# A change to a kernel

A Trainium2 kernel in raw Bass for eight cores. Each change is traced through the code before it is run; then its result is given, and at the end why.

## The inputs

From the reference program:

~~~python
kernel_name = 'mk_xattn_ffn_d4_seqx_r8_05b3f1'
~~~

The reference program's inputs, by name, type and shape, before any split over the cores:

~~~text
x: float32 [4, 256, 256]
ctx_2048: float32 [4, 256, 256]
itok_BxS_0_1023: int32 [4, 256]
itok_BxS_13_99985: int32 [4, 256]
mask_BxS2_bk0: bool [4, 256]
L0_ffn_w1: float32 [704, 256]
L0_ffn_w2: float32 [256, 704]
L0_ffn_w3: float32 [704, 256]
L1_ffn_router_w: float32 [8, 256]
L1_ffn_w1: float32 [8, 352, 256]
L1_ffn_w2: float32 [8, 256, 176]
L2_xattn_W_kvc: float32 [256, 64]
L2_xattn_W_dq: float32 [256, 96]
L2_xattn_W_uq: float32 [96, 2048]
L2_xattn_W_qr: float32 [96, 1024]
L2_xattn_W_uk: float32 [64, 2048]
L2_xattn_W_kr: float32 [64, 64]
L2_xattn_W_uv: float32 [64, 2048]
L2_xattn_W_o: float32 [2048, 256]
L2_ffn_gate_weight: float32 [32, 256]
L2_ffn_gate_up_proj: float32 [32, 192, 256]
L2_ffn_down_proj: float32 [32, 256, 96]
L3_ffn_Wq: float32 [256, 256]
L3_ffn_Wk: float32 [256, 256]
L3_ffn_Wv: float32 [256, 256]
L3_ffn_Wo: float32 [256, 256]
L3_ffn_w_ln1: float32 [256]
L3_ffn_w_ln2: float32 [256]
L3_ffn_Wr: float32 [8, 256]
L3_ffn_Wg: float32 [8, 512, 256]
L3_ffn_Wu: float32 [8, 512, 256]
L3_ffn_Wd: float32 [8, 256, 512]
~~~

## The kernel

This version passes the check below. Parts that the changes do not touch are left out, as marked.

~~~python
from contextlib import ExitStack
import numpy as np
import concourse.bass as bass
from concourse import mybir
F32 = mybir.dt.float32
BF16 = mybir.dt.bfloat16
F32R = mybir.dt.float32r
I32 = mybir.dt.int32
U8 = mybir.dt.uint8
ALU = mybir.AluOpType
ACT = mybir.ActivationFunctionType
AX = mybir.AxisListType
NCORES = 8
P = 128
B, S, D = 4, 256, 256
T = S
NT = T // P
# ... lines 18 to 35 left out
QUADS = NT * H2 // 4
QUADS3 = H3 // 4
MOES = {"moe1": dict(E=8, F=176, same=False), "moe2": dict(E=32, F=96, same=False), "moe3": dict(E=4, F=256, same=True)}
first = 0
for m in MOES.values():
    m["N"] = m["E"] * m["F"] // P
    m["first"] = first
    first += m["N"]
REST1 = MOES["moe1"]["F"] - P
ORDER1 = [e * (P + REST1) + f for some in (range(P), range(P, P + REST1)) for e in range(MOES["moe1"]["E"]) for f in some]
PIECES = 3
CHUNKS = first
RAW = 8
GATE_SLOTS = 3
DOWN_SLOTS = 10
GU_BANKS = 4
KEPT = 12
CB_BANKS = (4, 5, 6)
Y_FROM = 5
SHARE_FROM = 4
LEAD = {"moe1": 4, "moe2": 6, "moe3": 3}
LOADED_FIRST = RAW + 6
# ... lines 58 to 64 stand in the diff
XN_ALL = {n: i + (1 if n == "moe4" else NT) for n, i in XN_TILES.items()}
TURNED = {n: i for i, n in enumerate(n for n in NORMED if n not in ("fp8", "ffn0"))}
MOVED = {n: i for i, n in enumerate(n for n in TURNED if n != "moe3")}
MIXED = {n: i for i, n in enumerate((*MOES, "moe4"))}
WEIGHED = {n: i for i, n in enumerate(("moe3", "moe1", "moe2", "moe4"))}
CWT_BANK = {"moe3": 3, "moe1": 6, "moe2": 6}
PAIRED = {"moe1": 0}
PAIRED["moe2"] = PAIRED["moe1"] + -(-MOES["moe1"]["N"] // 2)
PAIRED["moe3"] = PAIRED["moe2"] + -(-MOES["moe2"]["N"] // 2)
SAVED = {n: i for i, n in enumerate(("attn1", "moe1", "attn2", "moe2", "moe3", "ln3"))}
IDLE = {"context": (6, 8), "ffn0": (6, 18), "turn0": (7, 6), "attn1": (1, 5), "moe1": (1, 6), "attn2": (3, 11), "moe2": (3, 11), "moe3": (3, 11), "attn3": (3, 17),
        "moe4": (3, 9)}
ROUTED = {n: i for i, n in enumerate(("moe1", "moe2", "moe4"))}
FILLS = {0: (("own", 4, 4), ("own", 5, 5)), 1: (("rope", 2, 7),), 2: (("own", 6, 7),), 3: (("own", 7, 7),), 4: (("rope", 3, 7),)}
FIRST_FILLS = (("own", 0, 4), ("rope", 0, 7), ("own", 1, 5), ("own", 2, 2), ("own", 3, 3), ("rope", 1, 6))
ALL_FILLS = FIRST_FILLS + tuple(f for i in sorted(FILLS) for f in FILLS[i])
ACT_FILLS = (("own", 2, 2), ("own", 3, 3))
DVE_FILLS = tuple(f for f in ALL_FILLS if f not in ACT_FILLS)
def fills_read(f):
    return DVE_FILLS.index(f) + 1
def chunk_moe(n):
    for name, m in MOES.items():
# ... lines 87 to 94 left out
        self.eng, self.sem, self.n = eng, sem, 0
# ... lines 96 to 100 left out
def build(nc, a, out):
    ctx = ExitStack()
    with ctx:
# ... lines 104 to 106 left out
        def sem(name):
            if name not in sems:
                sems[name] = ctx.enter_context(nc.semaphore(name))
            return sems[name]
        def arena(name, size, whole_dt=F32):
            whole = sb(name, [P, size // 4], whole_dt)
            end = [0]
            def piece(shape, dt=whole_dt, at=None):
                n = int(np.prod(shape[1:])) * mybir.dt.size(dt) // 4
                end[0] = end[0] if at is None else at // 4
                v = whole[0:shape[0], end[0]:end[0] + n]
                end[0] += n
                assert end[0] * 4 <= size, (name, end[0] * 4)
                v = v if dt == whole_dt else v.bitcast(dt)
                dims = [f"d{j}" for j in range(len(shape) - 1)]
                return v if len(dims) == 1 else v.rearrange(
                    f"p ({' '.join(dims)}) -> p {' '.join(dims)}", **dict(zip(dims, shape[1:])))
            return piece
        ps = ctx.enter_context(nc.psum_tensor("ps", [P, 8, 512], F32))
# ... lines 126 to 132 left out
        xnT = sb("xnT", [P, KD, T])
        x_hi, x_lo = (sb(n, [P, KD, T], F32R) for n in ("x_hi", "x_lo"))
# ... lines 135 to 140 left out
        rounding = sb("rounding", [P, 2])
        ones16 = sb("ones16", [1, P], BF16)
        zero16 = sb("zero16", [P, 512], BF16)
        ctxT = sb("ctxT", [P, KD, S])
        ctxTf = ctxT[:, :, :].rearrange("p k s -> p (k s)")
        ctx_sb = sb("ctx_sb", [P, KD, D])
        big = arena("big", 64 * 1024)
        w1T, w3T = (big([P, KD * F0]) for _ in range(2))
        w2T = big([FC0, NC0 * D])
        w1q, w3q = (big([P, KD, F0], BF16) for _ in range(2))
        w2q = big([FC0, NC0, D], BF16)
        WuqT, WukT, WuvT = big([P, H2, QC]), big([P, H2, KVC]), big([P, H2, KVC])
        Wo2 = big([P, H2, D])
        Wqr = big([QC, H2, R2])
        qs = [[big([P, 2, S], at=0 if j == 0 and p == 0 else None) for p in range(2)] for j in range(4)]
        E = [big([P, 4, S]) for _ in range(4)]
        ET = [big([P, 8, P]) for _ in range(2)]
        oT = [big([P, 8, P]) for _ in range(NT)]
        Wq3, Wk3 = (big([P, KD, H3 * HP3]) for _ in range(2))
        Wv3 = big([P, KD, D])
        Wo3 = big([P, QUADS3, D])
# ... lines 162 to 168 stand in the diff
        absolute = rounded([P, NC0 * D], at=0)
        q_hi, q_lo = rounded([P, 4, 2, S], at=0), rounded([P, 4, 2, S])
        small = arena("small", 16 * 1024)
        xq, xqT = small([P, NT, D], BF16), small([P, KD, T], BF16)
        ctxq = small([P, KD, S], BF16)
        ctxqf = ctxq.rearrange("p k s -> p (k s)")
        sg0, h0_first = small([P, 2, F0H]), small([P, 2, F0H])
        hq = [small([P, F0], BF16) for _ in range(NT)]
# ... lines 177 to 184 stand in the diff
        UNIT = KD * 512 + 2 * D
        units = [big([P, UNIT], at=4 * 1024), big([P, UNIT]), big([P, UNIT], at=40 * 1024)]
        early = len(units)
        units += [raw[:, 2 * j:2 * j + 2, :].rearrange("p r n -> p (r n)") for j in range(RAW // 2)]
        before_attn3 = len(units)
# ... lines 190 to 195 stand in the diff
        cwT, cwT3 = sb("cwT", [P, T], BF16), sb("cwT3", [P, T], BF16)
        amc, amx = (sb(n, [P, NT * KD]) for n in ("amc", "amx"))
        ds, qs8 = (sb(n, [P, 2, NT * KD]) for n in ("ds", "qs8"))
        dsx, dsw, qsx, qsw = ds[:, 0, :], ds[:, 1, :], qs8[:, 0, :], qs8[:, 1, :]
        amc_top, amc_diag = sb("amc_top", [4, 1]), sb("amc_diag", [4, 4])
        sxw = sb("sxw", [P, NT, KD, 2])
        wsum, wmean, wscale = (sb(n, [P, 3]) for n in ("wsum", "wmean", "wscale"))
        amr, deq, qsc, gsc, usc = (sb(n, [P, NT]) for n in ("amr", "deq", "qsc", "gsc", "usc"))
        amh, qsh, dqh = (sb(n, [P, NT]) for n in ("amh", "qsh", "dqh"))
        mask_words = sb("mask_words", [P, S // 4], I32)
        mask_all = mask_words[:, :].bitcast(U8)
        maskneg = sb("maskneg", [1, S], BF16)
        valid = sb("valid", [P, 1])
        mx1, es1, rs1 = (sb(n, [P, NT]) for n in ("mx1", "es1", "rs1"))
        logit, left = (sb(n, [P, NT, 48]) for n in ("logit", "left"))
        top, pick = (sb(n, [P, NT, 8]) for n in ("top", "pick"))
        rt = sb("rt", [P, NT])
        prob_ps, rest_ps = (ps[:, 7, at:at + 64].rearrange("p (t e) -> p t e", t=NT) for at in (64, 128))
        renorm_ps, sums_ps, out_ps = (ps[:, 7, at:at + NT * 8].rearrange("p (t e) -> p t e", t=NT) for at in (192, 224, 256))
        going_on = sb("going_on", [P, NT * 8])
        inv_ps = ps[:, 7, 288:288 + NT]
        prob, cw = sb("prob", [P, NT, 32]), sb("cw", [P, NT, 32])
# ... lines 218 to 222 left out
        absorbed = arena("absorbed", 12 * 1024)
        Aq, Aqr = absorbed([QC, H2, P]), absorbed([QC, H2, R2])
        owners2 = absorbed([P, 32, MOES["moe2"]["F"]], BF16, at=0)
# ... lines 226 to 263 left out
        def turned_cw(name):
            return bank16(CWT_BANK[name])[:, 2 * T:3 * T]
        def weighed(name, c):
            return ps[:, CB_BANKS[c // 2 % 3], c % 2 * T:(c % 2 + 1) * T]
# ... lines 268 to 273 left out
        def unit_parts(u):
            w = units[u % len(units)]
            return (w[:, 0:KD * 512].rearrange("p (k f) -> p k f", k=KD),
                    w[:, KD * 512:UNIT].rearrange("p (j d) -> p j d", j=2))
        block = ctx.enter_context(nc.Block())
        @block.sync
        def _(sp):
            def load(dst, name, sm):
                sp.dma_start(dst, a[name]).then_inc(sem(sm), 16)
# ... lines 283 to 289 left out
            sp.dma_start(mask_words[:, :], a["mask"].partition_broadcast(P).rearrange("p o t -> p (o t)")
# ... lines 291 to 305 left out
            def load_chunk(n):
                name, c = chunk_moe(n)
                if n >= RAW:
                    sp.wait_ge(sem("down_split"), n - RAW + 1)
                sp.dma_start(raw[:, n % RAW, 0:chunk_width(n)], a[f"{name}_w"][c]).then_inc(sem(f"raw{n % RAW}_loaded"), 16)
            for n in range(LOADED_FIRST):
                load_chunk(n)
            sp.wait_ge(sem("Aq_ready"), 2)
            sp.wait_ge(sem("Bo_ready"), 4)
            sp.wait_ge(sem("Aqr_ready"), 1)
            for dst, n in ((Wq3, "Wq3"), (Wk3, "Wk3"), (Wv3, "Wv3"), (Wo3, "Wo3")):
                load(dst, n, "attn3_loaded")
            for dst, n in ((wln1, "wln1"), (wln2, "wln2")):
                sp.dma_start(dst, a[n].partition_broadcast(P).rearrange("p o t -> p (o t)")).then_inc(sem("attn3_loaded"), 16)
            for n in range(LOADED_FIRST, CHUNKS):
                load_chunk(n)
            for u in range(UNITS):
                if u == 0:
                    sp.wait_ge(sem("attn2_y_ready"), QUADS)
                elif u == early:
                    sp.wait_ge(sem("down_split"), CHUNKS)
                elif u == before_attn3:
# ... lines 328 to 334 stand in the diff
        @block.gpsimd
        def _(pool):
            G = nc.gpsimd
            def inverse_root(name, to=rstd, n=NT):
                pool.wait_ge(sem("var_ready"), NORM[name] + 1)
                G.tensor_tensor(to[:, 0:n], rtmp[:, 0:n], neghalf[:, 0:n], ALU.pow).then_inc(sem("rstd_ready"), 1)
            def low_gate(n):
                width = gate_width(n)
                pool.wait_ge(sem("gate_hi_made"), n + 1)
                G.tensor_tensor(gate_lo[n % GATE_SLOTS][:, 0:width], raw[:, n % RAW, 0:width],
                                gate_hi[n % GATE_SLOTS][:, 0:width].bitcast(F32), ALU.subtract).then_inc(sem("gate_split"), 1)
            def low_down(n):
                pool.wait_ge(sem("down_hi_made"), n + 1)
                G.tensor_tensor(down_lo[n % DOWN_SLOTS], raw[:, n % RAW, gate_width(n):chunk_width(n)],
                                down_hi[n % DOWN_SLOTS].bitcast(F32), ALU.subtract).then_inc(sem("down_split"), 1)
            def first_low(n):
                for k in range(n, n + GATE_SLOTS):
                    low_gate(k)
                low_down(n)
            def low_parts(name, stop):
                m = MOES[name]
                for n in range(m["first"], m["first"] + m["N"]):
# ... lines 357 to 360 left out
            G.memset(neghalf[:, :], -0.5).then_inc(sem("filled"), 1)
            G.memset(wsum[:, :], 0.0).then_inc(sem("filled"), 1)
            G.memset(cw_parts[:, :, :], 0.0).then_inc(sem("filled"), 1)
            G.memset(mv[:, :, 2:3], LN_EPS).then_inc(sem("filled"), 1)
            G.memset(ones[:, :], 1.0).then_inc(sem("filled"), 1)
            G.memset(ones16[:, :], 1.0).then_inc(sem("filled"), 1)
            G.memset(zero16[:, :], 0.0).then_inc(sem("filled"), 1)
            G.memset(rounding[:, 0:1], ROUND)
            G.memset(rounding[:, 1:2], -ROUND).then_inc(sem("filled"), 1)
# ... lines 370 to 377 left out
            G.tensor_tensor(KT[:, :], KT[:, :], KT_sin, ALU.add).then_inc(sem("KT_ready"), 1)
            pool.wait_ge(sem("KT_hi_ready"), 1)
            G.tensor_tensor(KT_lo[:, :], KT[:, :], KT_hi[:, :].bitcast(F32), ALU.subtract).then_inc(sem("KT_split"), 1)
            inverse_root("attn2")
            for n, (_, j, _) in enumerate(ACT_FILLS):
                pool.wait_ge(sem("q_own_saved"), n + 1)
                q1 = qs[j][0][KVC:P, :, :]
                G.tensor_tensor(q1, q1, qcos[KVC:P, :].unsqueeze(1).to_broadcast([P - KVC, 2, S]), ALU.mult
                                ).then_inc(sem("q_own_turned"), 1)
            pool.wait_ge(sem("q_own_turned"), len(ACT_FILLS))
            for g in range(1, PAIRS // 2):
                pool.wait_ge(sem("q_fill_read"), fills_read(next(f for f in ALL_FILLS if f[:2] == ("rope", g))))
                for hp in (2 * g, 2 * g + 1):
                    q1, q2 = (q[KVC:P, :, :] for q in qs[hp % 4])
                    G.tensor_tensor(q1, q1, q2, ALU.add).then_inc(sem("q2_ready"), 1)
                pool.wait_ge(sem("q2_ready"), 2 * g + 2)
                for hp in (2 * g, 2 * g + 1):
                    pool.wait_ge(sem("q2_hi_ready"), hp + 1)
                    G.tensor_tensor(q_lo[:, hp % 4, :, :], qs[hp % 4][0], q_hi[:, hp % 4, :, :].bitcast(F32), ALU.subtract
                                    ).then_inc(sem("q2_split"), 1)
                pool.wait_ge(sem("q2_split"), 2 * g + 2)
            first_low(MOES["moe2"]["first"])
            inverse_root("moe2")
            low_parts("moe2", CHUNKS)
            inverse_root("moe3")
# ... lines 403 to 416 stand in the diff
            def high_gate(n):
                width = gate_width(n)
                act.wait_ge(sem(f"raw{n % RAW}_loaded"), 16 * (n // RAW + 1))
                if n >= GATE_SLOTS:
                    act.wait_ge(sem("gu_ready"), n - GATE_SLOTS + 1)
                A.copy(gate_hi[n % GATE_SLOTS][:, 0:width], raw[:, n % RAW, 0:width]).then_inc(sem("gate_hi_made"), 1)
            def high_down(n):
                if n >= DOWN_SLOTS:
                    act.wait_ge(sem("down_done"), n - DOWN_SLOTS + 1)
                A.copy(down_hi[n % DOWN_SLOTS], raw[:, n % RAW, gate_width(n):chunk_width(n)]).then_inc(sem("down_hi_made"), 1)
            def first_high(n):
                for k in range(n, n + GATE_SLOTS):
                    high_gate(k)
                high_down(n)
            def move_xnT(name, tiles=NT):
                act.wait_ge(sem("xn_turned"), KD * TURNED[name] + KD)
                A.copy(xnT[:, 1, 0:tiles * P], ps[:, 5, 0:tiles * P]).then_inc(sem("xnT_act"), 1)
            def save_x(name, tiles=NT):
                act.wait_ge(sem("xn_ready"), XN_ALL["attn3" if name == "ln3" else name])
                for t in range(tiles):
                    ins = A.copy(x[:, t, :], residual(name, t))
                ins.then_inc(sem("x_saved"), 1)
            def split_xT(name, tiles=NT):
                act.wait_ge(sem("xn_turned"), KD * TURNED[name] + KD)
                A.copy(x_hi[:, 1, 0:tiles * P], ps[:, 5, 0:tiles * P]).then_inc(sem("x_hi_act"), 1)
            def turn_back_cw(name):
                act.wait_ge(sem("cw_turned"), WEIGHED[name] + 1)
                A.copy(weights_row(name)[:, :], turned_cw(name)).then_inc(sem("cwT_made"), 1)
# ... lines 445 to 492 left out
            def move_Bo(q):
                act.wait_ge(sem("Bo_ready"), q + 1)
                A.copy(Bo[:, 2 * q:2 * q + 2, :].rearrange("p j d -> p (j d)"), ps[:, 2 + q % 2, :]).then_inc(sem("Bo_moved"), 1)
            for t in range(NT):
                act.wait_ge(sem("hq_turned"), 2 * t + 1)
                A.copy(hqT[t][:, 0:NC0 // 2, :].rearrange("p c t -> p (c t)"), bank16(4 * (1 - t))[0:FC0, 0:NC0 // 2 * P]
                       ).then_inc(sem("hqT_act"), 1)
            for t in range(NT):
                act.wait_ge(sem("Aq_ready"), t + 1)
                some = slice(t * H2 // 2, (t + 1) * H2 // 2)
                A.copy(Aq[:, some, 0:KVC], ps[0:QC, 6 + t, :].rearrange("p (h c) -> p h c", c=KVC)).then_inc(sem("Aq_moved"), 1)
# ... lines 504 to 508 left out
            A.copy(kvT[:, :], ps[0:KVC, 7, 0:S]).then_inc(sem("kvT_moved"), 1)
# ... lines 510 to 513 left out
            for t in range(NT):
                act.wait_ge(sem("e1_turned"), t + 1)
                A.copy(ET1[:, t, :], ps[:, t, S:2 * S]).then_inc(sem("et1_ready"), 1)
# ... lines 517 to 519 left out
            A.copy(kvc[:, :, :].rearrange("p t c -> p (t c)"), ps[:, 7, S:S + KD * KVC]).then_inc(sem("kvc_moved"), 1)
# ... lines 521 to 525 left out
            def moe_silu(name, stop=CHUNKS):
                m = MOES[name]
                side = 0 if m["same"] else 1
                for c in range(m["N"]):
# ... lines 530 to 532 left out
                    act.wait_ge(sem("gu_ready"), n + 1)
                    if c >= KEPT:
                        act.wait_ge(sem("h_made"), PAIRED[name] + (c - KEPT) // 2 + 1)
                    A.activation(kept_sg[:, c % KEPT, :], ps[:, bank, 0:T], ACT.Silu)
                    A.copy(kept_u[:, c % KEPT, :], ps[:, bank, side * T:(side + 1) * T]).then_inc(sem("sg_ready"), 1)
# ... lines 538 to 547 left out
            A.copy(KT_hi[:, :], KT[:, :]).then_inc(sem("KT_hi_ready"), 1)
# ... lines 549 to 551 left out
            A.copy(qcT[:, :], ps[0:QC, 7, 0:S]).then_inc(sem("latent_moved"), 1)
            def query_hi(g):
                for hp in (2 * g, 2 * g + 1):
# ... lines 555 to 557 left out
                    A.copy(q_hi[:, hp % 4, :, :], qs[hp % 4][0]).then_inc(sem("q2_hi_ready"), 1)
            def move_turned2(p):
                act.wait_ge(sem("attn_e_turned"), p + 1)
                if p >= 2:
                    act.wait_ge(sem("attn_o_done"), p - 1)
                half = slice(1, 2) if p >= SHARE_FROM else slice(0, 2)
                A.copy(ET[p % 2][:, 4 * half.start:8, :].rearrange("p j t -> p (j t)"),
                       ps[:, 4 + half.start:6, :].rearrange("p a n -> p (a n)")).then_inc(sem("attn_et_act"), 1)
            def query_hi_one(hp):
                act.wait_ge(sem("q2_ready"), hp + 1)
                A.copy(q_hi[:, hp, :, :], qs[hp][0]).then_inc(sem("q2_hi_ready"), 1)
            act.wait_ge(sem("down_done"), MOES["moe2"]["first"])
            query_hi_one(0)
            for f in ACT_FILLS:
                act.wait_ge(sem("q_filled"), ALL_FILLS.index(f) + 1)
                A.copy(qs[f[1]][0].rearrange("p h s -> p (h s)"), ps[:, f[2], :]).then_inc(sem("q_own_saved"), 1)
            query_hi_one(1)
            for i in range(QUADS + 3):
# ... lines 576 to 586 left out
                p = i - 3
                if 0 <= p < QUADS:
                    g, tt = p // 2, p % 2
                    act.wait_ge(sem("attn_o_done"), p + 1)
                    A.copy(oT[tt][:, 2 * g:2 * g + 2, :].rearrange("p j t -> p (j t)"), ps[:, 6, tt * T:(tt + 1) * T]
                           ).then_inc(sem("attn2_oT_ready"), 1)
                if i in (0, 2, 4):
                    query_hi(i // 2 + 1)
                if QUADS <= i + 1 < QUADS + GATE_SLOTS:
                    if i + 1 == QUADS:
                        act.wait_ge(sem("attn_s_ready"), QUADS)
                    high_gate(MOES["moe2"]["first"] + i + 1 - QUADS)
            m2 = MOES["moe2"]
            high_down(m2["first"])
            act.wait_ge(sem("q_filled"), len(ALL_FILLS))
            A.copy(owners2, owner[:, :].unsqueeze(2).to_broadcast([P, 32, MOES["moe2"]["F"]])).then_inc(sem("owners2_made"), 1)
            save_x("moe2")
            move_xnT("moe2")
            split_xT("moe2")
            route_exp("moe2", 32)
            moe_silu("moe2")
# ... lines 608 to 621 stand in the diff
            def move_keys(i):
                act.wait_ge(sem("attn3_q_moved"), i + 1)
                if i >= 2:
                    act.wait_ge(sem("attn_s_ready"), QUADS + i - 1)
                A.copy(k3[i % 2], ps[:, 6 + i % 2, P:P + S]).then_inc(sem("attn3_k_moved"), 1)
            def move_o3(p):
                act.wait_ge(sem("attn_o_done"), QUADS + p + 1)
                if p >= 2:
# ... lines 630 to 638 stand in the diff
                    hh = 4 * i + h
                    score = head_scores(i, h)
                    ins = A.activation(score, score, ACT.Exp, bias=nmx[:, i % 2, h:h + 1], scale=-1.0,
                                       accum_out=es3[:, hh:hh + 1])
                ins.then_inc(sem("attn_e_ready"), 1)
            def move_turned3(p):
                act.wait_ge(sem("attn_e_turned"), QUADS + p + 1)
                if p >= 2:
                    act.wait_ge(sem("attn_o_done"), QUADS + p - 1)
                A.copy(ET[p % 2][:, 4:8, :].rearrange("p j t -> p (j t)"), ps[:, 5, :]).then_inc(sem("attn_et_act"), 1)
            exp3(0)
# ... lines 650 to 655 stand in the diff
                if p + 1 == QUADS3 - 1:
                    exp3(p + 1)
                move_turned3(p)
                if 2 <= p + 1 < QUADS3 - 1:
                    exp3(p + 1)
            move_o3(QUADS3 - 2)
            move_o3(QUADS3 - 1)
            act.wait_ge(sem("xn_ready"), XN_ALL["moe4"])
            A.copy(xl[:, 0, :], ps[:, 7, 0:D]).then_inc(sem("xl_saved"), 1)
            move_xnT("moe4", 1)
            split_xT("moe4", 1)
            route_exp("moe4", E4, 1)
            for u in range(UNITS + 1):
                if u < UNITS:
                    act.wait_ge(sem("gu_ready"), CHUNKS + u + 1)
                    if u >= 2:
                        act.wait_ge(sem("h4_made"), u - 1)
                    A.activation(sg4[u % 2], ps[:, u % SLOT_BANKS4, 0:D], ACT.Silu).then_inc(sem("sg4_ready"), 1)
                if u >= 1:
# ... lines 675 to 684 stand in the diff
                for t in range(tiles):
                    pe.wait_ge(sem("xn_ready"), XN_TILES[name] + t + 1)
                    for k in range(KD):
                        ins = pe.transpose(ps[:, 6 - k, t * P:(t + 1) * P], xn[:, t, k * P:(k + 1) * P], ident[:, :])
                        if t == tiles - 1:
                            ins.then_inc(sem("xn_turned"), 1)
            def idle_products(name):
                bank, n = IDLE[name]
                for _ in range(n):
                    pe.matmul(ps[:, bank, :], ident16[:, :], zero16[:, :], start=True, stop=True)
            def residual_first(stream, tiles):
                pe.matmul(ps[:, 7, 0:tiles * D], ones16[:, :], zero16[0:1, 0:tiles * D], start=True, stop=False,
                          skip_group_check=True)
                for t in range(tiles):
                    pe.matmul(ps[:, 7, t * D:(t + 1) * D], ident[:, :], stream[:, t, :], start=False, stop=False,
                              skip_group_check=True)
            def wait_xnT(name):
                pe.wait_ge(sem("xnT_act"), MOVED[name] + 1)
                pe.wait_ge(sem("xnT_dve"), MOVED[name] + 1)
            def turn16(name, bank):
                pe.wait_ge(sem(f"{name}_xq_ready"), 1)
                for k in range(KD):
                    for t in range(NT):
                        at = (k * NT + t) * P
                        ins = pe.transpose(bank16(bank)[:, at:at + P], xq[:, t, k * P:(k + 1) * P], ident16[:, :])
# ... lines 710 to 762 left out
            def turn_hq(t):
                pe.wait_ge(sem(f"hq{t}_ready"), 1)
                for c in range(NC0):
                    half, at = c // (NC0 // 2), c % (NC0 // 2) * P
                    ins = pe.transpose(bank16(4 * (1 - t) + half)[0:FC0, at:at + P], hq[t][:, c * FC0:(c + 1) * FC0],
# ... lines 768 to 850 left out
            def moe_matmuls(name):
                m = MOES[name]
                def gate_up(c):
# ... lines 854 to 858 left out
                    for j in range(len(hi)):
                        passes = [(w, v, k) for w, v in ((hi, x_hi), (lo, x_hi), (hi, x_lo)) for k in range(KD)]
                        for i, (w, v, k) in enumerate(passes):
                            if v is x_lo and c == 0:
                                pe.wait_ge(sem("x_split"), KD * MIXED[name] + k + 1)
                            ins = pe.matmul(ps[:, c % GU_BANKS, j * T:(j + 1) * T], w[j][:, k, :], v[:, k, :],
                                            start=(i == 0), stop=(i == len(passes) - 1))
                    ins.then_inc(sem("gu_ready"), 1)
                def down(c):
# ... lines 868 to 871 left out
                    for h, w in ((h_hi, hi), (h_hi, lo), (h_lo, hi)):
                        if h is h_lo:
                            pe.wait_ge(sem("h_ready"), PAIRED[name] + i + 1)
                        for t in range(NT):
                            at = c % 2 * T + t * P
                            ins = pe.matmul(ps[:, 7, t * D:(t + 1) * D], h[i % 2][:, at:at + P], w,
                                            start=False, stop=False, skip_group_check=True)
                    ins.then_inc(sem("down_done"), 1)
# ... lines 880 to 893 left out
                for c in range(m["N"]):
# ... lines 895 to 898 left out
                    down(c)
# ... lines 900 to 916 left out
            def fill2(f):
                kind, j, bank = f
                before = [g for g in ALL_FILLS[:ALL_FILLS.index(f)] if g[2] == bank]
# ... lines 920 to 933 left out
            for i in range(QUADS + 4):
# ... lines 935 to 966 left out
                if 0 <= p < QUADS:
# ... lines 968 to 974 left out
                    for e in range(2):
                        o = ps[e * KVC:(e + 1) * KVC, 6, tt * T:(tt + 1) * T].rearrange("p (j t) -> p j t", t=P)
                        for c in range(KD):
                            ins = pe.matmul(o, kvc[:, c, :], turned[:, e::2, c, :], start=(c == 0), stop=(c == KD - 1))
                    ins.then_inc(sem("attn_o_done"), 1)
# ... lines 980 to 982 left out
                for p in range(i - 3) if i == Y_FROM else range(i - 4, i - 3):
                    if i >= Y_FROM and p < QUADS:
                        tt = p % 2
                        pe.wait_ge(sem("attn2_oT_ready"), p + 1)
                        for k in (p // 2 * 2, p // 2 * 2 + 1):
                            ins = pe.matmul(ps[:, 7, tt * D:(tt + 1) * D], oT[tt][:, k, :], Bo[:, k, :], start=False,
                                            stop=False, skip_group_check=True)
# ... lines 990 to 1004 left out
                    pe.wait_ge(sem("attn3_k_moved"), i - 1)
# ... lines 1006 to 1017 left out
                pe.wait_ge(sem("attn3_k_moved"), i + 1)
# ... lines 1019 to 1045 left out
                    pe.wait_ge(sem("attn3_k_moved"), QUADS3)
                    residual_first(xl, 1)
                else:
                    pe.wait_ge(sem("attn3_oT_ready"), p)
# ... lines 1050 to 1053 left out
                ins.then_inc(sem("attn_o_done"), 1)
            def project3(p):
                pe.wait_ge(sem("attn3_oT_ready"), p + 1)
                pe.matmul(ps[:, 7, 0:D], o3T[p % 2], Wo3[:, p, :], start=False, stop=False, skip_group_check=True
                          ).then_inc(sem("attn3_y_ready"), 1)
            scores3(0)
            scores3(1)
            values3()
            queries_keys(2)
            queries_keys(3)
            for i in range(2, QUADS3 + 2):
                turn_probs3(i - 2)
                if i < QUADS3:
                    scores3(i)
                    outputs3(i - 2)
                if 3 <= i <= QUADS3:
                    project3(i - 3)
            for p in range(QUADS3 - 2, QUADS3):
                outputs3(p)
                project3(p)
            idle_products("moe4")
            turn_xn("moe4", 1)
            router("moe4", router4, E4, 1)
# ... lines 1077 to 1083 stand in the diff
                                    stop=(i == len(passes) - 1))
                ins.then_inc(sem("gu_ready"), 1)
            def turn_h4(u):
                pe.wait_ge(sem("h4_made"), u + 1)
                if u >= 2:
                    pe.wait_ge(sem("moe4_hT_ready"), u - 1)
                for j in range(2):
# ... lines 1091 to 1101 stand in the diff
            gate_up4(0)
            gate_up4(1)
            pe.wait_ge(sem("cw_ready"), WEIGHED["moe4"] + 1)
            pe.matmul(ps[:, 7, 0:D], ones16[:, :], zero16[0:1, 0:D], start=True, stop=False, skip_group_check=True)
            for u in range(UNITS + 1):
                if u + 2 < UNITS:
                    gate_up4(u + 2)
                if u < UNITS:
                    turn_h4(u)
                if u >= 1:
                    down4(u - 1)
        @block.vector
        def _(dve):
            ch = Chain(dve, sem("dve_steps"))
            V = nc.vector
            def norm_stats(name, src, square=False, tiles=range(NT)):
                for t in tiles:
                    ch.do(V.bn_stats(stats[:, t, :], src(t)))
                ch.sync()
                for t in tiles:
                    ch.do(V.bn_aggr(mv[:, t, 0:2], stats[:, t, :]))
                ch.sync()
# ... lines 1124 to 1138 left out
            def to_mean0(src):
                def one(t):
                    return V.tensor_scalar(xn[:, t, :], src(t), mv[:, t, 0:1], rstd[:, t:t + 1], ALU.subtract, ALU.mult)
# ... lines 1142 to 1150 left out
            def split_xT(name, tiles=NT):
                some = slice(0, tiles * P)
                dve.wait_ge(sem("xn_turned"), KD * TURNED[name] + 1)
                V.tensor_copy(x_hi[:, 0, some], ps[:, 6, some]).then_inc(sem("x_hi_dve"), 1)
                dve.wait_ge(sem("x_hi_dve"), MIXED[name] + 1)
                for k in range(KD):
                    if k:
                        dve.wait_ge(sem("x_hi_act"), MIXED[name] + 1)
                    V.tensor_tensor(x_lo[:, k, some], ps[:, 6 - k, some], x_hi[:, k, some].bitcast(F32), ALU.subtract
                                    ).then_inc(sem("x_split"), 1)
            def round_fp8(dst, v, scratch):
# ... lines 1162 to 1167 left out
                return V.tensor_tensor(dst, v, scratch, ALU.subtract)
# ... lines 1169 to 1206 left out
            V.tensor_copy(xqT.rearrange("p k t -> p (k t)"), bank16(0)[:, 0:KD * T]).then_inc(sem("fp8_xqT_ready"), 1)
# ... lines 1208 to 1235 left out
            V.tensor_scalar(xq.rearrange("p t d -> p (t d)"), xnf, ROUND, None, ALU.subtract).then_inc(sem("ffn0_xq_ready"), 1)
            clip_weights(1)
            dve.wait_ge(sem("ffn0_xq_turned"), 1)
            V.tensor_copy(xqT.rearrange("p k t -> p (k t)"), bank16(1)[:, 0:KD * T]).then_inc(sem("ffn0_xqT_ready"), 1)
            clip_weights(2)
            dve.wait_ge(sem("wr_clipped"), 3)
            V.tensor_scalar(w2q.rearrange("p c d -> p (c d)"), w2T, ROUND, None, ALU.subtract).then_inc(sem("w2q_ready"), 1)
# ... lines 1243 to 1252 left out
            ch.do(V.tensor_scalar(cw[:, :, 0], tge[:, 1, :], -1.0, 1.0, ALU.mult, ALU.add))
            for e in range(1, E_TOK - 1):
                ch.do(V.tensor_tensor(cw[:, :, e], tge[:, e, :], tge[:, e + 1, :], ALU.subtract))
            ch.do(V.tensor_copy(cw[:, :, E_TOK - 1], tge[:, E_TOK - 1, :]))
            ch.sync()
            dve.wait_ge(sem("filled"), 3)
            V.tensor_copy(cw_part(0, E_TOK, NT), cw[:, :, 0:E_TOK]).then_inc(sem("cw_ready"), 1)
# ... lines 1260 to 1278 left out
            V.tensor_scalar(hq[1], h0f[1], ROUND, None, ALU.subtract).then_inc(sem("hq1_ready"), 1)
# ... lines 1280 to 1289 left out
            V.tensor_scalar(maskneg[:, :], mask_all[0:1, :], 1.0, -16.0 * NEG, ALU.subtract, ALU.mult
# ... lines 1291 to 1303 left out
            V.tensor_scalar(segl[:, :], segf[:, :], float(LOOKBACK), None, ALU.subtract).then_inc(sem("Ak_ready"), 1)
# ... lines 1305 to 1333 left out
            def normed_cw(name, E_, miss, n):
                ch.do(V.scalar_tensor_tensor(cw[:, 0:n, 0:E_], left[:, 0:n, 0:E_], miss, prob_ps[:, 0:n, 0:E_],
                                             ALU.is_equal, ALU.mult))
                ch.sync()
                ch.do(V.tensor_reduce(rt[:, 0:n], cw[:, 0:n, 0:E_], AX.X, ALU.add))
# ... lines 1339 to 1342 left out
                if name not in MOES:
                    V.tensor_tensor(cw[:, 0:n, 0:E_], cw[:, 0:n, 0:E_], spread_rt, ALU.mult).then_inc(sem("cw_ready"), 1)
# ... lines 1345 to 1347 left out
                ch.do(V.tensor_tensor(rest, cw[:, 0:n, 0:E_], spread_rt, ALU.mult))
                ch.do(V.tensor_tensor(cw_part(0, E_, n), cw[:, 0:n, 0:E_], spread_rt, ALU.mult))
                ch.sync()
                ch.do(V.tensor_tensor(rest, rest, cw_part(0, E_, n), ALU.subtract))
# ... lines 1352 to 1354 left out
                V.tensor_tensor(cw_part(2, E_, n), rest, cw_part(1, E_, n), ALU.subtract).then_inc(sem("cw_ready"), 1)
# ... lines 1356 to 1358 left out
            def route_top2(name, n=NT):
# ... lines 1360 to 1370 left out
                V.tensor_tensor(prob[:, 0:n, 0:E_], lg, top[:, 0:n, 0:1].to_broadcast([P, n, E_]), ALU.subtract
# ... lines 1372 to 1376 left out
            def route_threshold(name):
# ... lines 1378 to 1385 left out
                V.tensor_tensor(prob[:, :, :], lg, rt[:, :].unsqueeze(2).to_broadcast([P, NT, E_]), ALU.subtract
# ... lines 1387 to 1415 left out
            def moe_hidden(name):
                m = MOES[name]
                for i in range(pairs(name)):
                    n, some = PAIRED[name] + i, min(2, m["N"] - 2 * i)
                    prod = ps[:, CB_BANKS[i % 3], 0:some * T]
# ... lines 1421 to 1429 left out
                    if i >= 2:
                        dve.wait_ge(sem("down_done"), m["first"] + 2 * i - 2)
                    V.tensor_copy(h_hi[i % 2][:, 0:some * T], prod).then_inc(sem("h_hi_ready"), 1)
                    dve.wait_ge(sem("h_hi_ready"), n + 1)
                    V.tensor_tensor(h_lo[i % 2][:, 0:some * T], prod, h_hi[i % 2][:, 0:some * T].bitcast(F32), ALU.subtract
                                    ).then_inc(sem("h_ready"), 1)
                dve.wait_ge(sem("down_done"), m["first"] + m["N"])
# ... lines 1437 to 1475 left out
            def read_fill2(f):
                kind, j, bank = f
                dve.wait_ge(sem("q_filled"), ALL_FILLS.index(f) + 1)
# ... lines 1479 to 1489 left out
            def query_lo(hp):
                dve.wait_ge(sem("q2_hi_ready"), hp + 1)
                V.tensor_tensor(q_lo[:, hp % 4, :, :], qs[hp % 4][0], q_hi[:, hp % 4, :, :].bitcast(F32), ALU.subtract
                                ).then_inc(sem("q2_split"), 1)
            own0, rope0, own1, _, _, rope1 = FIRST_FILLS
# ... lines 1495 to 1504 left out
            dve.wait_ge(sem("q_filled"), ALL_FILLS.index(rope1) + 1)
# ... lines 1506 to 1526 left out
                    dve.wait_ge(sem("attn_o_done"), p - 1)
# ... lines 1528 to 1546 left out
            for t in range(NT):
                ch.do(V.tensor_scalar(ps[:, t, 0:D], after_moe3(t), mv[:, t, 0:1], rstd[:, t:t + 1], ALU.subtract, ALU.mult))
# ... lines 1549 to 1577 left out
                    dve.wait_ge(sem("attn_o_done"), QUADS + p - 1)
# ... lines 1579 to 1584 left out
                          ).then_inc(sem("attn3_v_moved"), 1)
            for p in range(QUADS3):
                if p + 1 == QUADS3 - 1:
                    row_max3(p + 1)
                probs3(p)
                if p == 0:
                    move_queries(2)
                    move_queries(3)
                elif p + 1 < QUADS3 - 1:
                    row_max3(p + 1)
                if p < QUADS3 - 2:
                    move_turned3(p)
            move_turned3(QUADS3 - 2)
            move_turned3(QUADS3 - 1)
            dve.wait_ge(sem("attn3_y_ready"), QUADS3)
            own = range(1)
            def xl_tile(t):
                return ps[:, 7, t * D:(t + 1) * D]
            norm_stats("moe4", xl_tile, square=True, tiles=own)
            normed("moe4", lambda t: V.scalar_tensor_tensor(xn[:, t, :], xl_tile(t), rstd[:, t:t + 1], wln2,
                                                            ALU.mult, ALU.mult), own)
# ... lines 1606 to 1619 stand in the diff
                    ch.do(V.tensor_tensor(x[:, 0, :], x[:, 0, :], xl[:, 0, :], ALU.add))
                    ch.sync()
            dve.wait_ge(sem("down_done"), CHUNKS + UNITS)
            V.tensor_tensor(xn[:, 0, :], ps[:, 7, 0:D], x[:, 0, :], ALU.add).then_inc(sem("out_ready"), 1)
def _shared(i):
    c = np.ascontiguousarray
    def inner(w):
        w = np.swapaxes(w, -1, -2)
        s = w.shape
        return c(np.swapaxes(w.reshape(*s[:-2], s[-2] // P, P, s[-1]), -3, -2))
    def chunks(g, u, d):
        side = [inner(w.reshape(-1, P, D)).reshape(-1, P, D) for w in (g, u) if w is not None]
        return c(np.concatenate(side + [np.swapaxes(d, 1, 2).reshape(-1, P, D)], 2))
    def unit_chunks(g, u, d):
        side = [inner(w.reshape(UNITS, 2 * P, D)) for w in (g, u)]
        gu = np.concatenate(side, 3).reshape(UNITS, P, -1)
        down = np.swapaxes(d, 1, 2).reshape(UNITS, 2, P, D).transpose(0, 2, 1, 3).reshape(UNITS, P, -1)
        return c(np.concatenate([gu, down], 2))
    def heads(w, h):
        return c(w.reshape(w.shape[0], h, -1).transpose(2, 1, 0))
    def padded(w):
        some = np.zeros((*w.shape[:-1], H3, HP3), w.dtype)
# ... lines 1642 to 1646 left out
    return {
        "w1T": inner(i["L0_ffn_w1"]).reshape(P, -1), "w3T": inner(i["L0_ffn_w3"]).reshape(P, -1),
        "w2T": c(i["L0_ffn_w2"].T.reshape(NC0, FC0, D).transpose(1, 0, 2)).reshape(FC0, -1),
# ... lines 1650 to 1653 left out
        "moe3_w": chunks(ctx, None, ctx), "moe4_w": unit_chunks(i["L3_ffn_Wg"], i["L3_ffn_Wu"], i["L3_ffn_Wd"]),
        "Wkvc": inner(i["L2_xattn_W_kvc"].T), "Wdq": inner(i["L2_xattn_W_dq"].T),
# ... lines 1656 to 1659 left out
        "Wo3": c(padded(i["L3_ffn_Wo"]).T.reshape(QUADS3, P, D).transpose(1, 0, 2)),
# ... lines 1661 to 1672 left out
def _own(i, core):
# ... lines 1674 to 1682 left out
    return {
        "x": tiles(i["x"][b]), "tok": tiles(i["itok_BxS_13_99985"][b]), "seg": tiles(i["itok_BxS_0_1023"][b]),
        "ctx": c(ctx.reshape(KD, P, D).transpose(1, 0, 2)),
        "ctxT": c(ctx.T.reshape(KD, P, S).transpose(1, 0, 2)),
# ... lines 1687 to 1702 left out
~~~

## The check

Each version is built for the chip and then run in the instruction-level simulator with its race detector on. The run must end, and the outputs must be finite and agree with the reference within bounds. A version can fail by a data race, a semaphore race, a deadlock, NaN or inf, wrong values, a read of memory that it has not written, or a refusal by the build. The simulator fills memory that was never written with NaN and refuses most reads of bytes that still belong to an earlier tile. The race detector takes semaphore waits and drains, with what follows from them, as order. Queue order serves between TensorE's matmuls and transposes, except in the row-tile case below; on another engine it does not order a compute instruction's write after an earlier compute instruction's read, whatever the distance. It also counts as data races, when nothing orders them, two engines on one PSUM bank and 32-partition quadrant, reads included; two matmuls from different row tiles of one tiling mode into one bank and quadrant; and two Pool instructions in which different Q7 cores both read or both write the same 16 partitions, the cores being counted from each operand's start partition. A wait on an engine's compute instruction covers its earlier compute instructions. Most reads of SBUF or PSUM bytes last written under another tensor's name are refused, padding included.

## Change 1, to the kernel above

~~~diff
--- before.py
+++ after.py
@@ -58,7 +58,12 @@
 E4, F4 = 8, 512
 UNITS = E4 * F4 // (2 * P)
 SPLIT4 = 4
+DOWN4 = 3
+LOW4 = 2
+DVE_LOW4 = (7, 10, 13)
 SLOT_BANKS4 = 3
+POOL_LOW4 = [("gate", u) for u in range(SPLIT4)] + [("down", u) for u in range(LOW4)] + [
+    ("gate", u) for u in range(SPLIT4, UNITS) if u not in DVE_LOW4]
 NORM = {n: i for i, n in enumerate(("fp8", "ffn0", "attn1", "moe1", "attn2", "moe2", "moe3", "ln3", "attn3", "moe4"))}
 NORMED = {n: i for i, n in enumerate(n for n in NORM if n != "ln3")}
 XN_TILES = {n: NT * i for n, i in NORMED.items()}
@@ -162,7 +167,7 @@
         wln1, wln2 = big([P, D]), big([P, D])
         v3 = big([P, NT, H3, HP3], at=0)
         kept_sg, kept_u = big([P, KEPT, T], at=16 * 1024), big([P, KEPT, T])
-        rounded = arena("rounded", 41 * 1024, F32R)
+        rounded = arena("rounded", 44 * 1024, F32R)
         h_hi, h_lo = ([rounded([P, 2 * T]) for _ in range(2)] for _ in range(2))
         down_hi, down_lo = ([rounded([P, D]) for _ in range(DOWN_SLOTS)] for _ in range(2))
         gate_hi, gate_lo = ([rounded([P, 2 * D]) for _ in range(GATE_SLOTS)] for _ in range(2))
@@ -177,8 +182,7 @@
         hqT = [small([FC0, NC0, P], BF16) for _ in range(NT)]
         E1, ET1 = small([P, NT, S], at=0), small([P, NT, S])
         sg4, h4 = ([small([P, T], at=0 if j == 0 and n == 0 else None) for j in range(2)] for n in range(2))
-        hT4 = [small([P, 2, P], at=10 * 1024 if j == 0 else None) for j in range(2)]
-        o3T = [small([P, P]) for _ in range(2)]
+        o3T = [small([P, P], at=12 * 1024 if j == 0 else None) for j in range(2)]
         k3 = [small([P, S], at=0 if j == 0 else None) for j in range(2)]
         q3 = [small([P, 4, P]) for _ in range(2)]
         raw = sb("raw", [P, RAW, 3 * D])
@@ -190,6 +194,8 @@
         units += [big([P, UNIT], at=16 * 1024 if j == 0 else None) for j in range(4)]
         gu4_hi = [rounded([P, KD, 512], at=0 if j == 0 else None) for j in range(SPLIT4)]
         gu4_lo = [rounded([P, KD, 512]) for _ in range(SPLIT4)]
+        d4_hi, d4_lo = ([rounded([P, 2, D]) for _ in range(n)] for n in (DOWN4, LOW4))
+        hT4_hi, hT4_lo = ([rounded([P, 2, P]), v[:, :, P:T]] for v in (x_hi, x_lo))
         owner = sb("owner", [P, 32], BF16)
         owners1 = sb("owners1", [P, MOES["moe1"]["E"], REST1], BF16)
         cw_parts = sb("cw_parts", [P, NT, P], BF16)
@@ -328,7 +334,7 @@
                     sp.wait_ge(sem("attn_o_done"), QUADS + QUADS3)
                 elif u >= len(units):
                     sp.wait_ge(sem("down_done"), CHUNKS + u - len(units) + 1)
-                sp.dma_start(units[u % len(units)], a["moe4_w"][u]).then_inc(sem(f"unit{u % len(units)}_loaded"), 16)
+                sp.dma_start(units[u % len(units)], a["moe4_w"][u]).then_inc(sem(f"unit{u % before_attn3}_loaded"), 16)
             sp.wait_ge(sem("out_ready"), 1)
             sp.dma_start(out, xn[:, 0, :]).then_inc(sem("stored"), 16)
             sp.wait_ge(sem("stored"), 16)
@@ -403,14 +409,19 @@
             low_parts("moe3", CHUNKS)
             inverse_root("ln3")
             inverse_root("attn3", rstd2)
-            def low_parts4(units):
-                for u in units:
-                    pool.wait_ge(sem("gu4_hi_made"), u + 1)
-                    G.tensor_tensor(gu4_lo[u % SPLIT4], unit_parts(u)[0], gu4_hi[u % SPLIT4].bitcast(F32), ALU.subtract
-                                    ).then_inc(sem("gu4_split"), 1)
-            low_parts4(range(SPLIT4))
+            def low_gate4(u):
+                pool.wait_ge(sem("gu4_hi_made"), u + 1)
+                G.tensor_tensor(gu4_lo[u % SPLIT4], unit_parts(u)[0], gu4_hi[u % SPLIT4].bitcast(F32), ALU.subtract
+                                ).then_inc(sem("pool4_low"), 1)
+            for u in range(SPLIT4):
+                low_gate4(u)
+            for u in range(LOW4):
+                pool.wait_ge(sem("d4_hi_made"), u + 1)
+                G.tensor_tensor(d4_lo[u], unit_parts(u)[1], d4_hi[u].bitcast(F32), ALU.subtract).then_inc(sem("pool4_low"), 1)
             inverse_root("moe4", n=1)
-            low_parts4(range(SPLIT4, UNITS))
+            for u in range(SPLIT4, UNITS):
+                if u not in DVE_LOW4:
+                    low_gate4(u)
         @block.scalar
         def _(act):
             A = nc.scalar
@@ -608,14 +619,19 @@
             save_x("moe3")
             split_xT("moe3")
             moe_silu("moe3")
-            def high_part4(u):
-                act.wait_ge(sem(f"unit{u % len(units)}_loaded"), 16 * (u // len(units) + 1))
+            def high_gate4(u):
+                act.wait_ge(sem(f"unit{u % before_attn3}_loaded"), 16 * (u // before_attn3 + 1))
                 if u >= SPLIT4:
                     act.wait_ge(sem("gu_ready"), CHUNKS + u - SPLIT4 + 1)
                 A.copy(gu4_hi[u % SPLIT4], unit_parts(u)[0]).then_inc(sem("gu4_hi_made"), 1)
+            def high_down4(u):
+                act.wait_ge(sem(f"unit{u % before_attn3}_loaded"), 16 * (u // before_attn3 + 1))
+                if u >= DOWN4:
+                    act.wait_ge(sem("down_done"), CHUNKS + u - DOWN4 + 1)
+                A.copy(d4_hi[u % DOWN4], unit_parts(u)[1]).then_inc(sem("d4_hi_made"), 1)
             act.wait_ge(sem("down_done"), CHUNKS)
-            high_part4(0)
-            high_part4(1)
+            high_gate4(0)
+            high_gate4(1)
             save_x("ln3", 1)
             A.copy(xl[:, 0, :], ps[:, 0, 0:D]).then_inc(sem("xl_saved"), 1)
             move_xnT("attn3")
@@ -630,9 +646,9 @@
                     act.wait_ge(sem("attn3_y_ready"), p - 1)
                 A.copy(o3T[p % 2], ps[:, 6, 0:P]).then_inc(sem("attn3_oT_ready"), 1)
             move_keys(0)
-            high_part4(2)
+            high_gate4(2)
             move_keys(1)
-            high_part4(3)
+            high_gate4(3)
             def exp3(i):
                 act.wait_ge(sem("attn_max_ready"), QUADS + i + 1)
                 for h in range(4):
@@ -650,6 +666,8 @@
             exp3(1)
             move_keys(2)
             move_keys(3)
+            for u in range(DOWN4):
+                high_down4(u)
             for p in range(QUADS3):
                 if p >= 2:
                     move_o3(p - 2)
@@ -675,10 +693,12 @@
                     act.wait_ge(sem("moe4_h_turned"), u)
                     if u >= 3:
                         act.wait_ge(sem("down_done"), CHUNKS + u - 2)
-                    A.copy(hT4[(u - 1) % 2].rearrange("p j t -> p (j t)"), ps[:, 3 + (u - 1) % 2, 0:D]
-                           ).then_inc(sem("moe4_hT_ready"), 1)
+                    A.copy(hT4_hi[(u - 1) % 2], ps[:, 3 + (u - 1) % 2, 0:D].rearrange("p (j t) -> p j t", j=2)
+                           ).then_inc(sem("moe4_hT_hi"), 1)
                 if u + SPLIT4 < UNITS:
-                    high_part4(u + SPLIT4)
+                    high_gate4(u + SPLIT4)
+                if DOWN4 <= u + 1 < UNITS:
+                    high_down4(u + 1)
         @block.tensor
         def _(pe):
             def turn_xn(name, tiles=NT):
@@ -1077,7 +1097,10 @@
             def gate_up4(u):
                 if u >= SLOT_BANKS4:
                     pe.wait_ge(sem("h4_made"), u - SLOT_BANKS4 + 1)
-                pe.wait_ge(sem("gu4_split"), u + 1)
+                if u in DVE_LOW4:
+                    pe.wait_ge(sem("dve4_low"), DVE_LOW4.index(u) + 1)
+                else:
+                    pe.wait_ge(sem("pool4_low"), POOL_LOW4.index(("gate", u)) + 1)
                 passes = [(v, w, k) for v, w in ((x_hi, gu4_hi), (x_lo, gu4_hi), (x_hi, gu4_lo)) for k in range(KD)]
                 for i, (v, w, k) in enumerate(passes):
                     ins = pe.matmul(ps[:, u % SLOT_BANKS4, :], v[:, k, 0:P], w[u % SPLIT4][:, k, :], start=(i == 0),
@@ -1091,11 +1114,16 @@
                     ins = pe.transpose(ps[:, 3 + u % 2, j * P:(j + 1) * P], h4[u % 2][:, j * P:(j + 1) * P], ident[:, :])
                 ins.then_inc(sem("moe4_h_turned"), 1)
             def down4(u):
-                _, d = unit_parts(u)
                 pe.wait_ge(sem("moe4_hT_ready"), u + 1)
-                for j in range(2):
-                    ins = pe.matmul(ps[:, 7, 0:D], hT4[u % 2][:, j, :], d[:, j, :], start=False, stop=False,
-                                    skip_group_check=True)
+                if u < LOW4:
+                    pe.wait_ge(sem("pool4_low"), POOL_LOW4.index(("down", u)) + 1)
+                else:
+                    pe.wait_ge(sem("d4_split"), u - LOW4 + 1)
+                d_hi, d_lo = d4_hi[u % DOWN4], d4_lo[u % LOW4]
+                for v, w in ((hT4_hi, d_hi), (hT4_hi, d_lo), (hT4_lo, d_hi)):
+                    for j in range(2):
+                        ins = pe.matmul(ps[:, 7, 0:D], v[u % 2][:, j, :], w[:, j, :], start=False, stop=False,
+                                        skip_group_check=True)
                 ins.then_inc(sem("down_done"), 1)
             pe.wait_ge(sem("x_split"), KD * len(MOES) + KD)
             pe.wait_ge(sem("x_hi_act"), MIXED["moe4"] + 1)
@@ -1606,14 +1634,34 @@
             move_xnT("moe4", 1)
             split_xT("moe4", 1)
             route_top2("moe4", 1)
-            for u in range(UNITS):
-                dve.wait_ge(sem("gu_ready"), CHUNKS + u + 1)
-                dve.wait_ge(sem("sg4_ready"), u + 1)
-                if u >= 2:
-                    dve.wait_ge(sem("moe4_h_turned"), u - 1)
-                e = u * 2 * P // F4
-                V.scalar_tensor_tensor(h4[u % 2], ps[:, u % SLOT_BANKS4, D:2 * D], cw[:, 0, e:e + 1], sg4[u % 2],
-                                       ALU.mult, ALU.mult).then_inc(sem("h4_made"), 1)
+            def turned_low4(u):
+                dve.wait_ge(sem("moe4_hT_hi"), u + 1)
+                V.tensor_tensor(hT4_lo[u % 2], ps[:, 3 + u % 2, 0:D].rearrange("p (j t) -> p j t", j=2),
+                                hT4_hi[u % 2].bitcast(F32), ALU.subtract).then_inc(sem("moe4_hT_ready"), 1)
+            def low_down4(u):
+                dve.wait_ge(sem("d4_hi_made"), u + 1)
+                dve.wait_ge(sem("down_done"), CHUNKS + u - LOW4 + 1)
+                V.tensor_tensor(d4_lo[u % LOW4], unit_parts(u)[1], d4_hi[u % DOWN4].bitcast(F32), ALU.subtract
+                                ).then_inc(sem("d4_split"), 1)
+            def low_gate4(u):
+                dve.wait_ge(sem("gu4_hi_made"), u + 1)
+                V.tensor_tensor(gu4_lo[u % SPLIT4], unit_parts(u)[0], gu4_hi[u % SPLIT4].bitcast(F32), ALU.subtract
+                                ).then_inc(sem("dve4_low"), 1)
+            for u in range(UNITS + 1):
+                if u < UNITS:
+                    dve.wait_ge(sem("gu_ready"), CHUNKS + u + 1)
+                    dve.wait_ge(sem("sg4_ready"), u + 1)
+                    if u >= 2:
+                        dve.wait_ge(sem("moe4_h_turned"), u - 1)
+                    e = u * 2 * P // F4
+                    V.scalar_tensor_tensor(h4[u % 2], ps[:, u % SLOT_BANKS4, D:2 * D], cw[:, 0, e:e + 1], sg4[u % 2],
+                                           ALU.mult, ALU.mult).then_inc(sem("h4_made"), 1)
+                if u >= 1:
+                    turned_low4(u - 1)
+                if LOW4 <= u < UNITS:
+                    low_down4(u)
+                if u + 3 in DVE_LOW4:
+                    low_gate4(u + 3)
                 if u == 2:
                     dve.wait_ge(sem("x_saved"), SAVED["ln3"] + 1)
                     dve.wait_ge(sem("xl_saved"), 2)
~~~

### Trace

1. The diff, hunk by hunk.
- Constants: `DOWN4 = 3`, `LOW4 = 2`, `DVE_LOW4 = (7, 10, 13)`, list `POOL_LOW4`.
- `rounded` grows from 41 to 44 KiB.
- `hT4` leaves `small`; `o3T` gets `at=12 * 1024`.
- New `d4_hi`, `d4_lo`, `hT4_hi`, `hT4_lo`, the last two partly in `x_hi`, `x_lo`.
- SP: unit semaphores go modulo `before_attn3` instead of `len(units)`.
- Pool: `gu4_split` becomes `pool4_low`; two down low parts are added.
- Act: `high_gate4`, `high_down4`; hT copy to `hT4_hi` with `moe4_hT_hi`.
- PE: `gate_up4` waits on two semaphores; `down4` makes three passes.
- DVE: `turned_low4`, `low_down4`, `low_gate4`, loop to `UNITS + 1`.

2. Space and placement. The `gu4` pieces are 8 x 4 KiB = 32 KiB. `d4_hi` takes 3 x 2 KiB (32-38), `d4_lo` 2 x 2 KiB (38-42), and the generator calls `rounded([P, 2, P])` twice at 1 KiB each (42-44). The end is 45056 bytes = 44 x 1024, so the assert holds exactly. The old `hT4` filled 10-12 KiB of `small`, so `o3T` keeps 12-13 KiB. The whole SBUF total cannot be formed from the printed lines; growth is 3 KiB. Four semaphore names come (net of `gu4_split`) and four unit semaphores go: 11 become 7.

3. Do the new `rounded` bytes still serve moe3? `h` takes 8 KiB, `down` 20 KiB, `gate` 12 KiB, so `gate_hi/lo` lie at 28-40 KiB. Act runs `high_down4(0)` after `act.wait_ge(sem("down_done"), CHUNKS)`, when every moe3 matmul is finished. Pool writes `d4_lo[0]` only after `d4_hi_made` >= 1, which follows that wait. The suspicion ends there.

4. Unit semaphores. `early` = 3, `before_attn3` = 7, `len(units)` = 11, UNITS = 16. Semaphore 0 serves units 0, 7, 14, with waits 16, 32, 48. Can unit 7's load raise semaphore 0 while unit 0 is awaited? Load 7 waits for `attn_o_done` >= QUADS + QUADS3, which needs Act's `exp3(3)`, issued after `high_gate4(0..3)` and `high_down4(0..2)`. Unit 11 shares semaphore 4 with unit 4 and waits for `down_done` CHUNKS+1. That needs hT of unit 0, copied at Act u=1, after `high_gate4(4)` at u=0 has met 16. Unit 12 against 5: CHUNKS+2, Act u=2 after u=1. Unit 14 against 7: CHUNKS+4, hT(3) at Act u=4, after `high_gate4(7)` at u=3. Unit 15 against 8 has the same distance.

5. The second wait in `high_down4` differs. At Act u=2, `high_down4(3)` waits for unit 3 >= 16 while load 10 may be raising the same semaphore. At u=3, `high_down4(4)` does so beside load 11. Could the wrong increments meet it? The full 16 of the right unit was already established on Act by `high_gate4`, earlier in the same stream, so the wait depends on no later increment. For u=7, `high_gate4(7)` established 32 before load 14. This holds for every u.

6. Pool counts. `POOL_LOW4` is gates 0-3, downs 0-1, then gates 4, 5, 6, 8, 9, 11, 12, 14, 15. The Pool code emits exactly this order. PE waits 5 for down 0, 6 for down 1, 7 for gate 4, 10 for gate 8, 15 for gate 15. DVE gates 7, 10, 13 give `dve4_low` 1, 2, 3, issued at DVE u=4, 7, 10. Each semaphore has one incrementing engine.

7. `gu4_lo` slots with two writers. Slot 3: Pool writes unit 3, DVE 7, Pool 11, Pool 15. DVE waits for `gu4_hi_made` >= 8; Act made that after `gu_ready` CHUNKS+4, so `gate_up4(3)` is finished, and it had waited for Pool. Pool's 11 waits for hi 12, made after `gu_ready` CHUNKS+8, past `gate_up4(7)`. Ordered both ways.

8. `d4` slots. `high_down4(3)` overwrites slot 0 after `down_done` CHUNKS+1; `down4(0)` had waited for Pool's low part, so both readers are past. `high_down4(15)` waits CHUNKS+13, covering `down4(12)`. `low_down4(2)` writes `d4_lo[0]` after CHUNKS+1; `low_down4(15)` waits CHUNKS+14, covering `down4(13)`. PE waits `d4_split` 1 at u=2 and 14 at u=15; DVE makes 14 of them (u=2..15). The unit bytes DVE reads are ordered through `d4_hi_made`, since Act had waited for the load. Load 11 overwrites unit 0 only after `down4(0)`, which follows all four split readers.

9. `hT4` slots. `hT4_hi[1]` is `x_hi[:, :, P:T]`; moe4 writes and reads only `0:P` (`split_xT("moe4", 1)`, `v[:, k, 0:P]`), so there is no overlap, and moe3's reads ended before `down_done` CHUNKS. Is the low write protected, having no `down_done` wait of its own? `turned_low4(v)` waits for `moe4_hT_hi` v+1. Act reached that after `down_done` CHUNKS+v-1 for v >= 2, so `down4(v-2)` has read `hT4_lo`. The wait in Act closes it.

10. PSUM. Banks 3 and 4: Act reads, DVE reads only after `moe4_hT_hi`. `turn_h4(u)` waits for `moe4_hT_ready` u-1, now from DVE after its own read of u-2; Act's read is covered transitively. Banks 0-2: DVE reads after `sg4_ready`, PE rewrites after `h4_made`. Bank 7 is PE only until the final `down_done` wait. One PSUM input per DVE instruction, and all operands start at partition 0.

11. Deadlock. At DVE u=5: h4(5) needs `gate_up4(5)` at PE u=3; `turned_low4(4)` needs Act u=5, which needs `turn_h4(4)` (h4_made 5, already given) and `down_done` +3. `low_down4(5)` needs hi 6 from Act u=4 and `down_done` +4, that is `down4(3)` at PE u=4. PE u=4 needs `gate_up4(6)` (Pool), h4_made 5, hT_ready 4 and `d4_split` 2, all from DVE u<=4. At DVE u=4, `low_gate4(7)` needs `high_gate4(7)` at Act u=3, which needs `gu_ready` +4. First trip: `down4(0)` at PE u=1 needs `turned_low4(0)` at DVE u=1, hence Act u=1. Last: u=16 runs `turned_low4(15)`, Act's copy of 15, then `down4(15)`. No cycle. Pool's `low_down` before `inverse_root("moe4", n=1)` needs only `high_down4(0..1)`, issued before the attention loop.

12. Legality and values. The three passes hi·hi, hi·lo, lo·hi use F32R operands written as F32R by Act, DVE or Pool; shapes are [128,128] and [128,256] into `ps[:, 7, 0:D]` with `start=False` after the zeroing matmul. Only lo·lo is dropped, as in the other MoEs. `A.copy` with `j t` dims matches 2 x 128.

13. Weighing. No fault is found on any schedule. The riskiest new access is DVE's write to `hT4_lo`, closed by Act's `down_done` wait behind `moe4_hT_hi`; the repeated unit waits of step 5 and the unseen SBUF total are the remaining doubt. The forecast is that the version passes.

Verdict before the run: it passes the check (chance of passing: 84 in 100).

### Result

The version passed the check. It also gave the right result on a Trainium2 chip.

## Why change 1 passed

A near version failed with a data race:

~~~text
RaceCondition: Single-core race (core 0)
WRITE(small) without proper synchronization with prior op READ(small) which is PE instruction #1321, but this WRITE is only synchronized with PE instructions through #1320.
Prior Instruction I-3025 :  PE Matmult wait:S[attn3_k_moved]>=4 out=[dt.float32@ps_set+1024:[[4096, 128], [1, 256]]] in=[dt.float32@small_set+256:[[4096, 128], [1, 256]], dt.float32@small_set+1024:[[4096, 128], [1, 128]]] start_tensor_calc=True stop_tensor_calc=True tile_size=(128, 128) tile_position=(0, 0) 
[cut]
~~~

From that version to this one:

~~~diff
--- before.py
+++ after.py
@@ -183,5 +183,5 @@
         E1, ET1 = small([P, NT, S], at=0), small([P, NT, S])
         sg4, h4 = ([small([P, T], at=0 if j == 0 and n == 0 else None) for j in range(2)] for n in range(2))
-        o3T = [small([P, P]) for _ in range(2)]
+        o3T = [small([P, P], at=12 * 1024 if j == 0 else None) for j in range(2)]
         k3 = [small([P, S], at=0 if j == 0 else None) for j in range(2)]
         q3 = [small([P, 4, P]) for _ in range(2)]
~~~

The easiest place to break was the address of `o3T`. The change deletes `hT4`, whose `at=10 * 1024` had also placed the pieces after it: two of 1 KiB each, so `o3T` began at 12 KiB. Without an address of its own, `o3T` would follow `sg4`/`h4`, which end at 4 KiB, and fill 4 to 5 KiB. There lies `q3[1]`: `k3` takes 0 to 2 KiB and the two 2 KiB `q3` pieces take 2 to 4 and 4 to 6 KiB.

The near version had exactly that layout. Its message names a matmul that waits for `attn3_k_moved` >= 4 and reads `small_set+256` (byte 1024, `k3[1]`) and `small_set+1024` (byte 4096, `q3[1]`, first head). That fits `scores3(3)`. The cut message does not print the write. Only the address of `o3T` differs between the versions, and at 4 KiB `o3T[0]` covers exactly the first head of `q3[1]`, so the write is the copy into `o3T[0]`, first made in `move_o3(0)`. That copy's own wait is for the `attn_o_done` of `outputs3(0)`, and the loop issues `scores3(3)` one trip later. Act's earlier wait in `move_turned3(1)` reaches only `turn_probs3(1)`, which stands just before `scores3(3)`; that agrees with the message's #1320 and #1321.

`at=12 * 1024 if j == 0 else None` restores 12 to 13 KiB, clear of `q3`. The deciding rule comes from the code, where `piece` continues at the last end, and from the message: a write needs an order after an earlier read of the same bytes.

The trace in hindsight. The forecast was right. Step 2 decided it: "`o3T` keeps 12-13 KiB" recounts correctly. The step did not set those bytes against `q3[1]` at 4 to 6 KiB, so it closed the risk without naming what the address prevents. Steps 4 to 11 recount correctly: the Pool counts 5, 6, 7, 10 and 15, the `d4_split` total of 14, and the `down_done` distances. The pass settles the doubt in step 5 about repeated unit waits on shared semaphores and the SBUF total that step 2 could not form. Step 3 relied on the printed `down_done` wait, and no step rested on a guess at left-out lines.

To carry over. When a change removes a piece that carried an explicit `at=` from a bump-allocated arena, recompute the address of every piece that followed it and compare it with the overlays live at the same time, including reads issued in later loop trips.
